# First full version of a conditioned three-tap local-attention residual layer, written in direct Bass with split float32r matmuls and a software pipeline over five engines

A Trainium2 kernel in raw Bass, reviewed for correctness before it was run.

## The reference

~~~python
import numpy as np
import jax
import jax.numpy as jnp
def _softmax(x, axis=-1):
    return jax.nn.softmax(x, axis=axis)
def _gelu(x):
    return jax.nn.gelu(x, approximate=True)
def _silu(x):
    return jax.nn.silu(x)
def _sigmoid(x):
    return jax.nn.sigmoid(x)
def _layernorm(x, axis=-1, eps=1e-05):
    m = jnp.mean(x, axis=axis, keepdims=True)
    v = jnp.var(x, axis=axis, keepdims=True)
    return (x - m) / jnp.sqrt(v + eps)
def _scatter_add(tgt, idx, src, axis=0):
    return tgt.at[idx].add(src)
def _segment_sum(src, seg, n):
    return jax.ops.segment_sum(src, seg, n)
kernel_name = 'mk_cond_resid_d1_seqx_r2_9ccacd'
def setup_inputs(seed: int=0):
    np.random.seed(seed)
    _w = jnp.asarray
    def _rec_inputs():
        import jax
        import jax.numpy as jnp
        _rk = jax.random.key(seed)
        x = -0.000125 + 0.9999 * jax.random.normal(jax.random.fold_in(_rk, 1), (4, 1024, 512), jnp.float32)
        _lenS = 1024 - jax.random.randint(jax.random.fold_in(_rk, 7), (4,), 0, max(1, 1024 // 4) + 1, jnp.int32)
        _lenS2 = 1024 - jax.random.randint(jax.random.fold_in(_rk, 8), (4,), 0, max(1, 1024 // 4) + 1, jnp.int32)
        cond_1024 = 0.00782532 + 1.00527 * jax.random.normal(jax.random.fold_in(_rk, 11), (4, 512), jnp.float32)
        return (x, cond_1024)
    x, cond_1024 = _rec_inputs()
    def _L0_cond_setup():
        import jax, jax.numpy as jnp
        import numpy as np
        NHID = 512
        NHEAD = 16
        HEAD_DIM = 64
        B, L = (8, 2048)
        key = jax.random.key(seed)
        ks = jax.random.split(key, 12)
        s_in = 1.0 / np.sqrt(NHID)
        s_o = 1.0 / np.sqrt(NHEAD * HEAD_DIM)
        return {'x': jax.random.normal(ks[0], (B, L, NHID), dtype=jnp.float32), 'ax': jax.random.normal(ks[1], (B, NHID), dtype=jnp.float32), 'WQ_w': jax.random.normal(ks[2], (NHID, NHEAD * HEAD_DIM), dtype=jnp.float32) * s_in, 'WQ_b': jnp.zeros((NHEAD * HEAD_DIM,), dtype=jnp.float32), 'WK_w': jax.random.normal(ks[3], (NHID, NHEAD * HEAD_DIM), dtype=jnp.float32) * s_in, 'WK_b': jnp.zeros((NHEAD * HEAD_DIM,), dtype=jnp.float32), 'WV_w': jax.random.normal(ks[4], (NHID, NHEAD * HEAD_DIM), dtype=jnp.float32) * s_in, 'WV_b': jnp.zeros((NHEAD * HEAD_DIM,), dtype=jnp.float32), 'WO_w': jax.random.normal(ks[5], (NHEAD * HEAD_DIM, NHID), dtype=jnp.float32) * s_o, 'WO_b': jnp.zeros((NHID,), dtype=jnp.float32)}
    _L0_cond_all = _L0_cond_setup()
    _L0_cond_in = {k: v for k, v in _L0_cond_all.items() if k in ('WQ_w', 'WQ_b', 'WK_w', 'WK_b', 'WV_w', 'WV_b', 'WO_w', 'WO_b')}
    del _L0_cond_all
    return {'x': x, 'cond_1024': cond_1024, 'L0_cond_WQ_w': _L0_cond_in['WQ_w'], 'L0_cond_WQ_b': _L0_cond_in['WQ_b'], 'L0_cond_WK_w': _L0_cond_in['WK_w'], 'L0_cond_WK_b': _L0_cond_in['WK_b'], 'L0_cond_WV_w': _L0_cond_in['WV_w'], 'L0_cond_WV_b': _L0_cond_in['WV_b'], 'L0_cond_WO_w': _L0_cond_in['WO_w'], 'L0_cond_WO_b': _L0_cond_in['WO_b']}
def reference(x, cond_1024, L0_cond_WQ_w, L0_cond_WQ_b, L0_cond_WK_w, L0_cond_WK_b, L0_cond_WV_w, L0_cond_WV_b, L0_cond_WO_w, L0_cond_WO_b):
    import jax
    import jax.numpy as jnp
    def _L0_cond_ref(x, ax, WQ_w, WQ_b, WK_w, WK_b, WV_w, WV_b, WO_w, WO_b):
        import jax, jax.numpy as jnp
        import numpy as np
        NHID = 512
        NHEAD = 16
        HEAD_DIM = 64
        B, L = (8, 2048)
        Bx, Lx, H = x.shape
        nh, d = (NHEAD, HEAD_DIM)
        q = (x @ WQ_w + WQ_b).reshape(Bx, Lx, nh, d)
        k = (x @ WK_w + WK_b).reshape(Bx, Lx, nh, d)
        ak = (ax @ WK_w + WK_b).reshape(Bx, 1, nh, d)
        av = (ax @ WV_w + WV_b).reshape(Bx, 1, nh, d)
        pad_k = jnp.pad(k, ((0, 0), (1, 1), (0, 0), (0, 0)))
        k_shift = jnp.stack([pad_k[:, t:Lx + t] for t in range(3)], axis=3)
        akb = jnp.broadcast_to(ak, (Bx, Lx, nh, d))[:, :, :, None, :]
        avb = jnp.broadcast_to(av, (Bx, Lx, nh, d))[:, :, :, None, :]
        K = jnp.concatenate([akb, k_shift], axis=3)
        V = jnp.concatenate([avb, k_shift], axis=3)
        scores = jnp.einsum('blhd,blhjd->blhj', q, K) / jnp.sqrt(jnp.float32(d))
        alphas = jax.nn.softmax(scores, axis=-1)
        att = jnp.einsum('blhj,blhjd->blhd', alphas, V).reshape(Bx, Lx, nh * d)
        return att @ WO_w + WO_b
    x = x + _L0_cond_ref(x, cond_1024, L0_cond_WQ_w, L0_cond_WQ_b, L0_cond_WK_w, L0_cond_WK_b, L0_cond_WV_w, L0_cond_WV_b, L0_cond_WO_w, L0_cond_WO_b)
    return x
_drawn_inputs = setup_inputs
def setup_inputs(seed=0):
    import zlib
    import numpy as np
    out = dict(_drawn_inputs(seed))
    spreads = {'L0_cond_WQ_b': (0.0, 0.1),
     'L0_cond_WK_b': (0.0, 0.1),
     'L0_cond_WV_b': (0.0, 0.301),
     'L0_cond_WO_b': (0.0, 0.1)}
    factors = {}
    for name, (base, spread) in spreads.items():
        noise = np.random.default_rng([zlib.crc32(name.encode()), seed]).standard_normal(out[name].shape)
        drawn = base * np.exp(spread * noise) if base else spread * noise
        out[name] = jnp.asarray(drawn.astype(out[name].dtype))
    for name, factor in factors.items():
        out[name] = (out[name] * factor).astype(out[name].dtype)
    return out
~~~

## The kernel

A first version; none has passed the check yet.

The kernel gives each of the 128 partitions a run of 32 consecutive tokens, so the three shifted keys of a token are the key tiles of neighbouring steps and no cross-partition shift is needed. Weights, activations and biases are split into a float32r high part and a float32r remainder, and three matmul passes recover near-fp32 accuracy. TensorE projects keys and queries, transposes the attention result and applies the output weights. VectorE does the scores and softmax, ScalarE evacuates PSUM and takes the exponential, and GpSimd makes remainders and sums the weighted taps. The first and last four-step groups are unrolled and the middle runs in `Fori`, with staging buffers reused during start-up to fit SBUF.

~~~python
from contextlib import ExitStack
import concourse.bass as bass
from concourse import mybir
F32 = mybir.dt.float32
F32R = mybir.dt.float32r
ALU = mybir.AluOpType
ACT = mybir.ActivationFunctionType
AX = mybir.AxisListType
P = 128
C = 512
HEADS = 16
HD = 64
CH = HEADS * HD
CK = C // P
HK = CH // P
HALF = 512
TILES = 32
SLOTS = 4
SCALE = HD ** -0.5
TAPS = 4
AUX = TAPS - 1
def build(nc, xT, x, condT, wq, wk, wv, wo, bqk, bv, bo, ident_in, masks_in, out):
    with ExitStack() as ctx:
        def sb(name, shape, dt=F32):
            return ctx.enter_context(nc.sbuf_tensor(name, shape, dt))
        def ps(name, shape):
            return ctx.enter_context(nc.psum_tensor(name, shape, F32))
        def sem(name):
            return ctx.enter_context(nc.semaphore(name))
        wk_hi, wk_lo = sb("wk_hi", [P, CK, CH], F32R), sb("wk_lo", [P, CK, CH], F32R)
        wq_hi, wq_lo = sb("wq_hi", [P, CK, CH], F32R), sb("wq_lo", [P, CK, CH], F32R)
        wo_hi, wo_lo = sb("wo_hi", [P, HK, C], F32R), sb("wo_lo", [P, HK, C], F32R)
        products = sb("products", [P, TAPS, CH])
        weighted = sb("weighted", [P, TAPS, CH])
        keys = sb("keys", [P, SLOTS, CH])
        aux_key = sb("aux_key", [P, CH])
        aux_value = sb("aux_value", [P, CH])
        att = sb("att", [P, CH])
        attT_hi, attT_lo = sb("attT_hi", [P, HK, P], F32R), sb("attT_lo", [P, HK, P], F32R)
        xT_raw = sb("xT_raw", [P, 2, CK, P])
        xT_hi, xT_lo = sb("xT_hi", [P, SLOTS, CK, P], F32R), sb("xT_lo", [P, SLOTS, CK, P], F32R)
        cond_raw = sb("cond_raw", [P, CK, P])
        resid = sb("resid", [P, 2, C])
        out_sb = sb("out_sb", [P, 2, C])
        bo_rows = sb("bo_rows", [P, C])
        ident = sb("ident", [P, P])
        masks = sb("masks", [2, 3, P], F32R)
        low_row = sb("low_row", [2, 1])
        bias = sb("bias", [2, 2, CH], F32R)
        scores = sb("scores", [P, TAPS, HEADS])
        peak = sb("peak", [P, HEADS])
        shifted = sb("shifted", [P, TAPS, HEADS])
        expd = sb("expd", [P, TAPS, HEADS])
        total = sb("total", [P, HEADS])
        inverse = sb("inverse", [P, HEADS])
        alpha = sb("alpha", [P, TAPS, HEADS])
        bqk_raw = keys[0:2, 2:4, :]
        bqk_high = keys[0:2, 0:2, :]
        bv_row = att[0:1, :]
        masks_raw = aux_value[0:2, 0:3 * P].rearrange("q (m n) -> q m n", m=3)
        ones_row = masks_raw[0:1, 0, :]
        cond_hi, cond_lo = xT_hi[:, 3], xT_lo[:, 3]
        ps_k = ps("ps_k", [P, CH])
        ps_q = ps("ps_q", [P, CH])
        ps_t = ps("ps_t", [P, HK, P])
        ps_o = ps("ps_o", [P, C])
        wk_in = [sem(f"wk_in{c}") for c in range(CK)]
        wq_in = [sem(f"wq_in{c}") for c in range(CK)]
        wv_in = sem("wv_in")
        wo_in = [sem(f"wo_in{c}") for c in range(CK)]
        small_in = sem("small_in")
        cond_in = sem("cond_in")
        xT_in = [sem(f"xT_in{s}") for s in range(2)]
        resid_in = [sem(f"resid_in{s}") for s in range(2)]
        stored = [sem(f"stored{s}") for s in range(2)]
        w_hi_ready = sem("w_hi_ready")
        w_lo_ready = sem("w_lo_ready")
        wo_lo_ready = sem("wo_lo_ready")
        bias_hi_ready = sem("bias_hi_ready")
        masks_ready = sem("masks_ready")
        bias_ready = sem("bias_ready")
        rows_set = sem("rows_set")
        cond_hi_ready = sem("cond_hi_ready")
        cond_ready = sem("cond_ready")
        x_hi_ready = sem("x_hi_ready")
        x_ready = sem("x_ready")
        k_half_done = sem("k_half_done")
        k_ready = sem("k_ready")
        av_done = sem("av_done")
        av_ready = sem("av_ready")
        q_done = sem("q_done")
        q_used = sem("q_used")
        scores_ready = sem("scores_ready")
        peak_ready = sem("peak_ready")
        shifted_ready = sem("shifted_ready")
        exp_ready = sem("exp_ready")
        total_ready = sem("total_ready")
        inverse_ready = sem("inverse_ready")
        alpha_ready = sem("alpha_ready")
        weighted_ready = sem("weighted_ready")
        aux_weighted = sem("aux_weighted")
        pair_summed = sem("pair_summed")
        att_ready = sem("att_ready")
        attT_done = sem("attT_done")
        attT_hi_ready = sem("attT_hi_ready")
        attT_ready = sem("attT_ready")
        resid_ready = sem("resid_ready")
        o_done = sem("o_done")
        out_ready = sem("out_ready")
        block = ctx.enter_context(nc.Block())
        def pipeline(eng, step, last):
            for t in range(SLOTS):
                step(0, t)
            with eng.Fori(1, TILES // SLOTS - 1) as i:
                for r in range(SLOTS):
                    step(i, r)
            for t in range(TILES - SLOTS, last + 1):
                step(*divmod(t, SLOTS))
        def bcast_heads(row):
            return row.unsqueeze(2).to_broadcast([P, HEADS, HD])
        def by_head(row):
            return row.rearrange("p (h d) -> p h d", h=HEADS)
        @block.sync
        def _(sp):
            def load_x(u, slot):
                sp.dma_start(xT_raw[:, slot], xT[u]).then_inc(xT_in[slot], 16)
            sp.dma_start(xT_raw[:, 0], xT[0]).then_inc(xT_in[0], 16)
            for c in range(CK):
                sp.dma_start(products[:, c, :], wk[:, c, :]).then_inc(wk_in[c], 16)
            sp.dma_start(bqk_raw, bqk).then_inc(small_in, 16)
            sp.dma_start(masks_raw, masks_in).then_inc(small_in, 16)
            sp.dma_start(xT_raw[:, 1], xT[1]).then_inc(xT_in[1], 16)
            sp.dma_start(cond_raw[:], condT).then_inc(cond_in, 16)
            for c in range(CK):
                sp.dma_start(weighted[:, c, :], wq[:, c, :]).then_inc(wq_in[c], 16)
            sp.wait_ge(x_ready, 1)
            load_x(2, 0)
            sp.dma_start(bv_row, bv).then_inc(small_in, 16)
            sp.dma_start(bo_rows[:], bo).then_inc(small_in, 16)
            sp.dma_start(ident[:], ident_in).then_inc(small_in, 16)
            sp.wait_ge(w_hi_ready, CK)
            sp.wait_ge(w_lo_ready, CK)
            sp.dma_start(products[:], wv).then_inc(wv_in, 16)
            sp.wait_ge(x_ready, 2)
            load_x(3, 1)
            sp.wait_ge(w_hi_ready, 2 * CK)
            sp.wait_ge(w_lo_ready, 2 * CK)
            for c in range(CK):
                sp.dma_start(weighted[:, c, :], wo[:, c, :]).then_inc(wo_in[c], 16)
            def step(i, r):
                t, static = i * SLOTS + r, isinstance(i, int)
                if not (static and t + 4 > TILES + 1):
                    sp.wait_ge(x_ready, t + 3)
                    load_x(t + 4, r % 2)
                if not (static and t < 3):
                    sp.wait_ge(out_ready, t - 2)
                    sp.dma_start(out[:, t - 3, :], out_sb[:, (r + 1) % 2, :]).then_inc(stored[(r + 1) % 2], 16)
                if not (static and not 1 <= t <= TILES):
                    sp.dma_start(resid[:, (r + 1) % 2, :], x[:, t - 1, :]).then_inc(resid_in[(r + 1) % 2], 16)
            pipeline(sp, step, TILES + 2)
            for s in range(2):
                sp.wait_ge(stored[s], 16 * (TILES // 2))
        @block.tensor
        def _(pe):
            def three_passes(dst, hi, lo, w_hi, w_lo, last):
                for lhs, rhs, stop in ((hi, w_hi, False), (hi, w_lo, False), (lo, w_hi, last)):
                    mm = pe.matmul(dst, lhs, rhs, start=False, stop=stop)
                return mm
            def keys_of(hi, lo, mask, seq):
                if not (isinstance(seq, int) and seq == 0):
                    pe.wait_ge(k_ready, seq)
                for n in range(2):
                    cols = slice(n * HALF, (n + 1) * HALF)
                    pe.matmul(ps_k[:, cols], masks[:, mask, :], bias[:, 1, cols], start=True, stop=False)
                    for c in range(CK):
                        mm = three_passes(ps_k[:, cols], hi[:, c, :], lo[:, c, :],
                                          wk_hi[:, c, cols], wk_lo[:, c, cols], c == CK - 1)
                    mm.then_inc(k_half_done, 1)
            def queries_of(t, slot):
                if not (isinstance(t, int) and t == 0):
                    pe.wait_ge(q_used, t)
                for n in range(2):
                    cols = slice(n * HALF, (n + 1) * HALF)
                    pe.matmul(ps_q[:, cols], masks[:, 0, :], bias[:, 0, cols], start=True, stop=False)
                    for c in range(CK):
                        mm = three_passes(ps_q[:, cols], xT_hi[:, slot, c, :], xT_lo[:, slot, c, :],
                                          wq_hi[:, c, cols], wq_lo[:, c, cols], c == CK - 1)
                mm.then_inc(q_done, 1)
            def turn(n):
                pe.wait_ge(att_ready, n + 1)
                if not (isinstance(n, int) and n == 0):
                    pe.wait_ge(attT_ready, n)
                for c in range(HK):
                    mm = pe.transpose(ps_t[:, c, :], att[:, c * P:(c + 1) * P], ident[:])
                mm.then_inc(attT_done, 1)
            def output_of(n):
                pe.wait_ge(attT_ready, n + 1)
                if not (isinstance(n, int) and n == 0):
                    pe.wait_ge(out_ready, n)
                for c in range(HK):
                    for p, (lhs, rhs) in enumerate(((attT_hi, wo_hi), (attT_hi, wo_lo), (attT_lo, wo_hi))):
                        mm = pe.matmul(ps_o[:], lhs[:, c, :], rhs[:, c, :], start=(c == 0 and p == 0),
                                       stop=(c == HK - 1 and p == 2))
                mm.then_inc(o_done, 1)
            pe.wait_ge(masks_ready, 1)
            pe.wait_ge(bias_ready, 1)
            pe.wait_ge(w_lo_ready, CK)
            pe.wait_ge(x_ready, 1)
            keys_of(xT_hi[:, 0], xT_lo[:, 0], 1, 0)
            pe.wait_ge(x_ready, 2)
            keys_of(xT_hi[:, 1], xT_lo[:, 1], 0, 1)
            pe.wait_ge(cond_ready, 1)
            keys_of(cond_hi, cond_lo, 0, 2)
            def values_of_aux():
                pe.wait_ge(wv_in, 16)
                pe.wait_ge(small_in, 16 * 5)
                for n in range(2):
                    cols = slice(n * HALF, (n + 1) * HALF)
                    dst = ps_t.rearrange("p c n -> p (c n)")[:, cols]
                    pe.matmul(dst, ones_row, bv_row[:, cols], start=True, stop=False)
                    for c in range(CK):
                        mm = pe.matmul(dst, cond_raw[:, c, :], products[:, c, cols], start=False, stop=(c == CK - 1))
                mm.then_inc(av_done, 1)
            def step(i, r):
                t, static = i * SLOTS + r, isinstance(i, int)
                if not (static and t >= TILES):
                    pe.wait_ge(x_ready, t + 3)
                    slot = (r + 2) % SLOTS
                    keys_of(xT_hi[:, slot], xT_lo[:, slot], 2 if static and t == TILES - 1 else 0, t + 3)
                if static and t == 0:
                    values_of_aux()
                    pe.wait_ge(w_lo_ready, 2 * CK)
                if not (static and t < 2):
                    turn(t - 2)
                if not (static and t >= TILES):
                    queries_of(t, (r + 1) % SLOTS)
                if static and t == 2:
                    pe.wait_ge(wo_lo_ready, CK)
                if not (static and t < 2):
                    output_of(t - 2)
            pipeline(pe, step, TILES + 1)
        @block.scalar
        def _(act):
            def copy(dst, src):
                return act.activation(dst, src, ACT.Copy)
            def x_high(u, slot, count):
                act.wait_ge(xT_in[slot % 2], 16 * count)
                copy(xT_hi[:, slot], xT_raw[:, slot % 2]).then_inc(x_hi_ready, 1)
            def keys_out(dst, seq):
                for n in range(2):
                    cols = slice(n * HALF, (n + 1) * HALF)
                    act.wait_ge(k_half_done, 2 * seq + n + 1)
                    ins = copy(dst[:, cols], ps_k[:, cols])
                ins.then_inc(k_ready, 1)
            x_high(0, 0, 1)
            for c in range(CK):
                act.wait_ge(wk_in[c], 16)
                copy(wk_hi[:, c, :], products[:, c, :]).then_inc(w_hi_ready, 1)
            act.wait_ge(small_in, 32)
            copy(masks[:], masks_raw).then_inc(masks_ready, 1)
            copy(bqk_high.bitcast(F32R), bqk_raw).then_inc(bias_hi_ready, 1)
            x_high(1, 1, 1)
            act.wait_ge(cond_in, 16)
            copy(cond_hi, cond_raw[:]).then_inc(cond_hi_ready, 1)
            def wq_high(c):
                act.wait_ge(wq_in[c], 16)
                copy(wq_hi[:, c, :], weighted[:, c, :]).then_inc(w_hi_ready, 1)
            act.wait_ge(bias_ready, 1)
            keys_out(keys[:, 0], 0)
            wq_high(0)
            wq_high(1)
            x_high(2, 2, 2)
            keys_out(keys[:, 1], 1)
            wq_high(2)
            wq_high(3)
            keys_out(aux_key, 2)
            def exp_of(t):
                act.wait_ge(shifted_ready, t + 1)
                act.activation(expd[:], shifted[:], ACT.Exp, scale=SCALE).then_inc(exp_ready, 1)
            def step(i, r):
                t, static = i * SLOTS + r, isinstance(i, int)
                if not (static and not 1 <= t <= TILES):
                    exp_of(t - 1)
                if not (static and t >= TILES):
                    if not (static and t < 2):
                        act.wait_ge(weighted_ready, 3 * (t - 1))
                    keys_out(keys[:, (r + 2) % SLOTS], t + 3)
                if static and t == 0:
                    for c in range(CK):
                        act.wait_ge(wo_in[c], 16)
                        copy(wo_hi[:, 2 * c:2 * c + 2, :], weighted[:, c, :].rearrange("p (c n) -> p c n", c=2)).then_inc(w_hi_ready, 1)
                    act.wait_ge(av_done, 1)
                    copy(aux_value[:], ps_t.rearrange("p c n -> p (c n)")).then_inc(av_ready, 1)
                if not (static and t < 2):
                    act.wait_ge(attT_done, t - 1)
                    if not (static and t < 3):
                        act.wait_ge(o_done, t - 2)
                    copy(attT_hi[:], ps_t[:]).then_inc(attT_hi_ready, 1)
                if not (static and t + 3 > TILES + 1):
                    if static and t == 0:
                        act.wait_ge(k_half_done, 6)
                    if static and t == 1:
                        act.wait_ge(k_half_done, 2)
                    if not (static and t < 2):
                        act.wait_ge(q_done, t - 1)
                    x_high(t + 3, (r + 3) % SLOTS, 2 * i + (r + 3) // 2 + 1)
            pipeline(act, step, TILES + 1)
        @block.vector
        def _(dve):
            dve.memset(low_row[:], -1.0).then_inc(rows_set, 1)
            dve.wait_ge(rows_set, 1)
            dve.memset(low_row[0:1, :], 0.0).then_inc(rows_set, 1)
            def low(dst, raw, hi):
                return dve.tensor_tensor(dst, raw, hi.bitcast(F32), ALU.subtract)
            for c in range(CK):
                dve.wait_ge(w_hi_ready, c + 1)
                low(wk_lo[:, c, :], products[:, c, :], wk_hi[:, c, :]).then_inc(w_lo_ready, 1)
            dve.wait_ge(bias_hi_ready, 1)
            dve.wait_ge(rows_set, 2)
            dve.scalar_tensor_tensor(bias[:], bqk_high, low_row[:, 0:1], bqk_raw,
                                     ALU.mult, ALU.add).then_inc(bias_ready, 1)
            for c in range(CK):
                dve.wait_ge(w_hi_ready, CK + c + 1)
                low(wq_lo[:, c, :], weighted[:, c, :], wq_hi[:, c, :]).then_inc(w_lo_ready, 1)
            def scores_of(t, r):
                dve.wait_ge(q_done, t + 1)
                dve.wait_ge(k_ready, t + 4)
                for j in range(TAPS):
                    k = aux_key[:] if j == AUX else keys[:, (r + j) % SLOTS, :]
                    ins = dve.tensor_tensor(products[:, j, :], ps_q[:], k, ALU.mult)
                ins.then_inc(q_used, 1)
                dve.wait_ge(q_used, t + 1)
                dve.tensor_reduce(scores[:], products.rearrange("p j (h d) -> p (j h) d", h=HEADS), AX.X,
                                  ALU.add).then_inc(scores_ready, 1)
                dve.wait_ge(scores_ready, t + 1)
                dve.tensor_reduce(peak[:], scores.rearrange("p j h -> p h j"), AX.X, ALU.max).then_inc(peak_ready, 1)
                dve.wait_ge(peak_ready, t + 1)
                dve.tensor_tensor(shifted[:], scores[:], peak[:].unsqueeze(1).to_broadcast([P, TAPS, HEADS]),
                                  ALU.subtract).then_inc(shifted_ready, 1)
            def weigh(t, r):
                dve.wait_ge(exp_ready, t + 1)
                dve.tensor_reduce(total[:], expd.rearrange("p j h -> p h j"), AX.X, ALU.add).then_inc(total_ready, 1)
                dve.wait_ge(total_ready, t + 1)
                dve.reciprocal(inverse[:], total[:]).then_inc(inverse_ready, 1)
                dve.wait_ge(inverse_ready, t + 1)
                if not (isinstance(t, int) and t == 0):
                    dve.wait_ge(aux_weighted, t)
                dve.tensor_tensor(alpha[:], expd[:], inverse[:].unsqueeze(1).to_broadcast([P, TAPS, HEADS]),
                                  ALU.mult).then_inc(alpha_ready, 1)
                dve.wait_ge(alpha_ready, t + 1)
                if not (isinstance(t, int) and t == 0):
                    dve.wait_ge(att_ready, t)
                for j in range(AUX):
                    dve.tensor_tensor(by_head(weighted[:, j, :]), by_head(keys[:, (r + j) % SLOTS, :]),
                                      bcast_heads(alpha[:, j, :]), ALU.mult).then_inc(weighted_ready, 1)
            def low_attT(n):
                dve.wait_ge(attT_hi_ready, n + 1)
                if not (isinstance(n, int) and n == 0):
                    dve.wait_ge(o_done, n)
                dve.tensor_tensor(attT_lo[:], ps_t[:], attT_hi[:].bitcast(F32), ALU.subtract).then_inc(attT_ready, 1)
            def add_residual(n, slot, sent, first):
                dve.wait_ge(o_done, n + 1)
                dve.wait_ge(resid_ready, n + 1)
                if not first:
                    dve.wait_ge(stored[slot], sent)
                dve.tensor_tensor(out_sb[:, slot, :], ps_o[:], resid[:, slot, :], ALU.add).then_inc(out_ready, 1)
            def step(i, r):
                t, static = i * SLOTS + r, isinstance(i, int)
                if static and t == 0:
                    dve.wait_ge(av_done, 1)
                if not (static and t >= TILES):
                    scores_of(t, r)
                if static and t == 0:
                    dve.wait_ge(w_hi_ready, 3 * CK)
                    dve.wait_ge(wo_lo_ready, CK)
                if not (static and not 2 <= t <= TILES + 1):
                    add_residual(t - 2, r % 2, 16 * (2 * i + r // 2 - 1), static and t < 4)
                if not (static and t >= TILES):
                    weigh(t, r)
                if not (static and not 1 <= t <= TILES):
                    low_attT(t - 1)
            pipeline(dve, step, TILES + 1)
        @block.gpsimd
        def _(pool):
            def low(dst, raw, hi):
                return pool.tensor_tensor(dst, raw, hi.bitcast(F32), ALU.subtract)
            def x_low(u, slot):
                pool.wait_ge(x_hi_ready, u + 1)
                low(xT_lo[:, slot], xT_raw[:, slot % 2], xT_hi[:, slot]).then_inc(x_ready, 1)
            x_low(0, 0)
            x_low(1, 1)
            pool.wait_ge(cond_hi_ready, 1)
            low(cond_lo, cond_raw[:], cond_hi).then_inc(cond_ready, 1)
            x_low(2, 2)
            def step(i, r):
                t, static = i * SLOTS + r, isinstance(i, int)
                if not (static and t + 3 > TILES + 1):
                    x_low(t + 3, (r + 3) % SLOTS)
                if not (static and not 2 <= t <= TILES + 1):
                    slot = r % 2
                    pool.wait_ge(resid_in[slot], 16 * (2 * i + r // 2))
                    pool.tensor_tensor(resid[:, slot, :], resid[:, slot, :], bo_rows[:], ALU.add).then_inc(resid_ready, 1)
                if static and t == 0:
                    for c in range(CK):
                        pool.wait_ge(w_hi_ready, 2 * CK + c + 1)
                        low(wo_lo[:, 2 * c:2 * c + 2, :], weighted[:, c, :].rearrange("p (c n) -> p c n", c=2),
                            wo_hi[:, 2 * c:2 * c + 2, :]).then_inc(wo_lo_ready, 1)
                    pool.wait_ge(av_ready, 1)
                    pool.wait_ge(wo_lo_ready, CK)
                if not (static and t >= TILES):
                    pool.wait_ge(alpha_ready, t + 1)
                    if not (static and t == 0):
                        pool.wait_ge(att_ready, t)
                    pool.tensor_tensor(by_head(weighted[:, AUX, :]), by_head(aux_value[:]),
                                       bcast_heads(alpha[:, AUX, :]), ALU.mult).then_inc(aux_weighted, 1)
                    pool.wait_ge(weighted_ready, 3 * t + 2)
                    pool.tensor_tensor(weighted[:, 0, :], weighted[:, 0, :], weighted[:, 1, :],
                                       ALU.add).then_inc(pair_summed, 1)
                    pool.wait_ge(weighted_ready, 3 * t + 3)
                    pool.wait_ge(aux_weighted, t + 1)
                    pool.tensor_tensor(weighted[:, 2, :], weighted[:, 2, :], weighted[:, AUX, :],
                                       ALU.add).then_inc(pair_summed, 1)
                    pool.wait_ge(pair_summed, 2 * t + 2)
                    if not (static and t == 0):
                        pool.wait_ge(attT_done, t)
                    pool.tensor_tensor(att[:], weighted[:, 0, :], weighted[:, 2, :],
                                       ALU.add).then_inc(att_ready, 1)
            pool.wait_ge(small_in, 16 * 5)
            pipeline(pool, step, TILES + 1)
def kernel(**inputs):
    import numpy as np
    import concourse.bacc as bacc
    from concourse import mybir as mb
    from concourse.bass_utils import run_bass_kernel_spmd as run
    x = np.asarray(inputs["x"])
    batches, length, _ = x.shape
    runs = P // batches
    padded = np.pad(x, ((0, 0), (1, 1), (0, 0)))
    tiles = [padded[:, u:u + length:TILES, :][:, :runs].reshape(P, CK, P).transpose(2, 1, 0) for u in range(TILES + 2)]
    cond = np.repeat(np.asarray(inputs["cond_1024"]), runs, axis=0).reshape(P, CK, P).transpose(2, 1, 0)
    def weight(name, chunks):
        w = np.asarray(inputs[name])
        return w.reshape(chunks, P, w.shape[1]).transpose(1, 0, 2)
    def row(name):
        return np.asarray(inputs[name]).reshape(1, -1)
    masks = np.ones((2, 3, P), np.float32)
    masks[:, 1, 0::runs] = 0.0
    masks[:, 2, runs - 1::runs] = 0.0
    bqk = np.stack([row("L0_cond_WQ_b")[0], row("L0_cond_WK_b")[0]])
    arrays = {
        "xT": np.stack(tiles),
        "x_tokens": x.reshape(P, TILES, C),
        "condT": cond,
        "wq": weight("L0_cond_WQ_w", CK),
        "wk": weight("L0_cond_WK_w", CK),
        "wv": weight("L0_cond_WV_w", CK),
        "wo": weight("L0_cond_WO_w", HK).reshape(P, CK, CH),
        "bqk": np.stack([bqk, bqk]),
        "bv": row("L0_cond_WV_b"),
        "bo": np.broadcast_to(row("L0_cond_WO_b"), (P, C)),
        "ident": np.eye(P, dtype=np.float32),
        "masks": masks,
    }
    arrays = {k: np.ascontiguousarray(v) for k, v in arrays.items()}
    nc = bacc.Bacc("TRN2", target_bir_lowering=False, num_devices=1)
    args = [nc.dram_tensor("in_" + k, v.shape, mb.dt.from_np(v.dtype), kind="ExternalInput").ap() for k, v in arrays.items()]
    xT, x_ap, condT, wq, wk, wv, wo, bqk_ap, bv, bo, ident, masks_ap = args
    out = nc.dram_tensor("out", (P, TILES, C), mb.dt.float32, kind="ExternalOutput").ap()
    build(nc, xT, x_ap, condT, wq, wk, wv, wo, bqk_ap, bv, bo, ident, masks_ap, out)
    got = run(nc, [{"in_" + k: v for k, v in arrays.items()}], core_ids=[0])
    return got.results[0]["out"].reshape(batches, length, C)
~~~

## The check

The check is the build for the chip, then a run in the instruction-level simulator with its race detector on. The run must end, and the outputs must be finite and agree with the reference within bounds. The ways it can end:

A. it passes
B. a data race: two accesses to the same memory (SBUF, PSUM or DRAM) that nothing orders, a PSUM bank conflict among them
C. a semaphore race: a wait that different increments can meet, or an increment or clear that is not ordered with a wait and can change what the wait sees
D. deadlock or hang: instructions wait on each other for ever, whether the build finds the cycle, the simulator stops, or the run times out
E. NaN or inf turns up in an output or on the way
F. wrong values: finite, but they differ from the reference by more than the check allows
G. a read of memory that was never written or still holds another tile's data, or an access out of bounds
H. the build refuses the kernel: no space, an operand or instruction that the hardware rules do not allow, or a check of the builder such as low-precision accumulation
I. the chip stops the program with an error

## The review, before the run

**Least trusted place: `small_in`.** Five SP DMAs add 16 each to this one semaphore: `bqk`, `masks_in`, then `bv`, `bo` and `ident_in`. ScalarE waits part-way with `act.wait_ge(small_in, 32)` and then reads `masks_raw` and `bqk_raw`. The value 32 is meant to say that the first two have landed.

The last three are held back only by `sp.wait_ge(x_ready, 1)`. That count comes from `x_low(0, 0)` on GpSimd, which needs only `x_high(0, 0, 1)`. That call is ScalarE's first work, ahead of the four `wk` copies and ahead of the `small_in` wait. Nothing therefore orders the issue of `bv`, `bo` and `ident` after ScalarE's wait.

Any two of the five transfers can bring the count to 32, for instance `bv` and `bo`. The Trainium skill's DMA page says completion is not FIFO per issuing engine, and that DMAs in flight sharing a semaphore can fill each other's counts. ScalarE could then round stale `masks_raw` or `bqk_raw`. VectorE's `scalar_tensor_tensor` inherits the same weak order through `bias_hi_ready`.

Holding the last three behind `x_ready >= 2` would close it, since `x_high(1, 1, 1)` follows the wait; so would a second semaphore. The later waits for `16 * 5` need all five transfers and are sound.

**Other DMA semaphores.**
- `wk_in`, `wq_in` and `wo_in` have one semaphore per chunk.
- `xT_in`, `resid_in` and `stored` are split by slot. Each next load or store in a slot is issued only after the previous wait has passed (via `x_ready` or `out_ready`).
- Counts agree: `2 * i + (r + 3) // 2 + 1` is u//2+1 for u=t+3. `resid_in` at `2 * i + r // 2` and `stored` at one less are also right. The final `stored` waits are 256 per slot.

**Buffer reuse.**
- `keys` slot (t+2)%4 last held u=t-2, whose last reader is token t-2; `weighted_ready >= 3*(t-1)` covers it. Bias staging in `keys` is released by `bias_ready`.
- `xT_hi` slot for u=t+3 held u=t-1, last read by `queries_of(t-2)`; `q_done >= t-1` covers it. The condition tile in slot 3 is covered by `k_half_done >= 6`.
- `products` holding `wv` is protected by `av_done`. `weighted` holding `wo` is protected by `w_hi_ready >= 12` and `wo_lo_ready >= 4`.
- `att` holding `bv_row` and `aux_value` holding `ones_row` are released through `av_done` and `av_ready`.
- `attT_hi`, `attT_lo`, `out_sb` and `resid` are each ordered by `o_done`, `out_ready` or `stored`.

**PSUM.** 2+2+2+1 = 7 banks are used. ScalarE reads one half of `ps_k` while TensorE writes the other bank. `ps_t`, `ps_q` and `ps_o` are handed over by `attT_ready`, `q_used` and `out_ready`. Each accumulation group opens with one `start=True` over its whole bank.

**Deadlock.** In step t, VectorE's `add_residual(t-2)` needs `output_of(t-2)`, which needs `low_attT(t-2)` from step t-1. `low_attT(t-1)` needs ScalarE step t+1, whose key tile needs only GpSimd's first work in step t. The tail to step 33 and the SP tail to step 34 also close.

**Space and build.** SBUF comes to about 212,164 bytes per partition against about 212,800 usable: tight, but it fits. A smaller doubt is `tensor_reduce` writing `[P, 4, 16]` from a `(j h)`-merged input of 64 groups. The element counts agree.

**Values.** Tile u holds token u-1 of each run. Masks 1 and 2 zero the bias at batch edges, so padded keys are 0. `low_row` gives bias rows hi and raw-hi. Scale, tap order, condition value and residual bias match the reference.

A 0.16, B 0.07, C 0.60, D 0.02, E 0.01, F 0.02, G 0.02, H 0.09, I 0.01

Forecast: C

## The result

The version failed with a semaphore race.

~~~text
SemaphoreRace: Activation (I-1437) waits for semaphore $113 small_in >= 32, which can be met by SP (I-57) (incremented it to 16), SP (I-58) (incremented it to 32) and also by SP (I-68) (incremented it to 64), SP (I-69) (incremented it to 80): on hardware the wait may pass after either.
~~~

## The repair

A later version passed the same check. Against the failing version:

~~~diff
--- before.py
+++ after.py
@@ -69,6 +69,7 @@
         wv_in = sem("wv_in")
         wo_in = [sem(f"wo_in{c}") for c in range(CK)]
         small_in = sem("small_in")
+        late_in = sem("late_in")
         cond_in = sem("cond_in")
         xT_in = [sem(f"xT_in{s}") for s in range(2)]
         resid_in = [sem(f"resid_in{s}") for s in range(2)]
@@ -135,9 +136,9 @@
                 sp.dma_start(weighted[:, c, :], wq[:, c, :]).then_inc(wq_in[c], 16)
             sp.wait_ge(x_ready, 1)
             load_x(2, 0)
-            sp.dma_start(bv_row, bv).then_inc(small_in, 16)
-            sp.dma_start(bo_rows[:], bo).then_inc(small_in, 16)
-            sp.dma_start(ident[:], ident_in).then_inc(small_in, 16)
+            sp.dma_start(bv_row, bv).then_inc(late_in, 16)
+            sp.dma_start(bo_rows[:], bo).then_inc(late_in, 16)
+            sp.dma_start(ident[:], ident_in).then_inc(late_in, 16)
             sp.wait_ge(w_hi_ready, CK)
             sp.wait_ge(w_lo_ready, CK)
             sp.dma_start(products[:], wv).then_inc(wv_in, 16)
@@ -213,7 +214,7 @@
             keys_of(cond_hi, cond_lo, 0, 2)
             def values_of_aux():
                 pe.wait_ge(wv_in, 16)
-                pe.wait_ge(small_in, 16 * 5)
+                pe.wait_ge(late_in, 16 * 3)
                 for n in range(2):
                     cols = slice(n * HALF, (n + 1) * HALF)
                     dst = ps_t.rearrange("p c n -> p (c n)")[:, cols]
@@ -425,7 +426,7 @@
                         pool.wait_ge(attT_done, t)
                     pool.tensor_tensor(att[:], weighted[:, 0, :], weighted[:, 2, :],
                                        ALU.add).then_inc(att_ready, 1)
-            pool.wait_ge(small_in, 16 * 5)
+            pool.wait_ge(late_in, 16 * 3)
             pipeline(pool, step, TILES + 1)
 def kernel(**inputs):
     import numpy as np
~~~

## Which parts matter

Each of these was run through the same check:

- only the part of the repair at lines 72 to 72 (from `cond_in = sem("cond_in")`) of the failing version: failed with a semaphore race, as before
- the repair without its part at lines 138 to 140 (from `sp.dma_start(bv_row, bv).then_inc(small_in, 16)`) of the failing version: failed with a semaphore race, as before
- the repair without its part at lines 216 to 216 (from `pe.wait_ge(small_in, 16 * 5)`) of the failing version: deadlocked ("DeadlockException: Deadlock detected! / simulate(): machine quiescent with 46 timeline(s) still parked — deadlock: /   core 0 I-1479: parked on SemWait { wait: SyncWait { sync_type: semaphore, id: 135, ant_name: Some("av_done"), wait_mode: sem_ge_imm, wait_value: Some(1), wait_reg: None }, receive_overhead_ns: 8 }")
- the repair without its part at lines 428 to 428 (from `pool.wait_ge(small_in, 16 * 5)`) of the failing version: deadlocked ("DeadlockException: Deadlock detected! / simulate(): machine quiescent with 7 timeline(s) still parked — deadlock: /   core 0 I-1486: parked on SemWait { wait: SyncWait { sync_type: semaphore, id: 133, ant_name: Some("k_half_done"), wait_mode: sem_ge_imm, wait_value: Some(9), wait_reg: None }, receive_overhead_ns: 8 }")

## Why

**The fault.** One semaphore, `small_in`, takes 16 from each of five SP transfers. In code order these are `bqk`, `masks_in`, then `bv`, `bo` and `ident_in`, with cumulative totals 16, 32, 48, 64 and 80. ScalarE waits part-way:

`act.wait_ge(small_in, 32)`

It then copies `masks_raw` and `bqk_raw`. The wait is right only if the first two transfers supply the 32.

**Why nothing guarantees that.** The last three transfers are held back on SP only by `sp.wait_ge(x_ready, 1)`.
1. The first `x_ready` comes from `x_low(0, 0)` on GpSimd.
2. That needs only `x_high(0, 0, 1)`, which is ScalarE's first work.
3. ScalarE still has four waits on `wk_in` and four copies before it reaches its `small_in` wait.

SP can therefore issue `bv`, `bo` and `ident_in` while ScalarE's wait is still ahead. Issue order on SP does not fix completion order.

**The message.** The two increments meant for the wait are I-57 (to 16) and I-58 (to 32). The two rivals, I-68 (to 64) and I-69 (to 80), match `bo` and `ident_in` by their totals. The third transfer, `bv`, whose total would be 48, is not named. The text does not say why.

**The repair.** It moves the last three transfers to a new semaphore, `late_in`. `small_in` now receives 32 in all, so `wait_ge(small_in, 32)` can be met only when both transfers have finished. `late_in` receives 48 in all, and both of its waits ask for `16 * 3`. Every wait on these two semaphores now asks for the whole total, so this is a cure and does not merely silence the check.

The old TensorE wait for 80 also covered the mask row that is read as `ones_row`. That order survives: `pe.wait_ge(masks_ready, 1)` comes earlier on TensorE, and ScalarE posts `masks_ready` after its wait for 32.

**What the part runs show.**
- The declaration of `late_in` alone changes nothing: the semaphore race stays.
- Without the moved increments (lines 138 to 140) the race also stays. Moving the increments is what removes it.
- Without line 216, TensorE waits in `values_of_aux` for 80 on a semaphore that stops at 32. That wait stands before the matmul that posts `av_done`. Counting ScalarE's instructions from I-1437, the parked I-1479 is its `act.wait_ge(av_done, 1)` in step 0.
- Without line 428, GpSimd waits for 80 just before `pipeline(pool, step, TILES + 1)`. It has then done `x_low` for tiles 0 to 2 only, so `x_ready` stays at 3. TensorE finishes step 0, which brings `k_half_done` to 8, and parks in step 1 on `x_ready` 4. The parked I-1486 asks for `k_half_done` 9. That is ScalarE's `keys_out` for sequence 4, in step 1.

The two changed waits do not remove the race themselves. They must follow the increments, or the kernel deadlocks. No line of the repair is unrelated.

**Not settled.** The result reports only the race, so it does not show how the outputs of the failing version compare with the reference. Holding the three transfers behind `x_ready >= 2` instead was not run.

## On a chip

It could do harm: ScalarE could pass the wait early and round stale bytes into the masks and the bias, giving wrong keys and queries without an error. The Trainium skill's page "DMA: Bandwidth & Descriptors" says that transfers in flight on a shared semaphore can fill each other's counts, and that this has been seen on trn2 as stale reads. How often this kernel's timing would allow it is not shown.

## The review in hindsight

The review forecast the right letter and named the right wait. The deciding step was to ask what holds back the last three increments. It traced `sp.wait_ge(x_ready, 1)` through `x_low(0, 0)` to `x_high(0, 0, 1)`, and noted that this is "ahead of the four `wk` copies and ahead of the `small_in` wait". That left no order between the late transfers and the wait.

It also separated the partial wait for 32 from the waits for `16 * 5`, which need every increment. The repair removes the partial wait: every wait on `small_in` and `late_in` asks for a whole total.

Its example of two rival transfers was `bv` and `bo`, while the message names the increments to 64 and 80, which match `bo` and `ident_in`. That does not touch the argument. The second semaphore it mentioned is the repair that passed. Its other remedy, `x_ready >= 2`, was not run. The later version passed with everything outside these lines unchanged, which agrees with the parts the review called safe.

## What to carry to other kernels

For each semaphore that several DMAs increment, add up every increment that can arrive before each wait passes. A wait for less than that sum does not by itself show which transfers have landed; check that every DMA the wait is not meant to count is issued after the wait has passed, or after its issuer has waited for all the counted transfers, directly or through the signal of another engine that waited for them, since order on the issuing queue does not make completions arrive in order. When late transfers are split off to their own semaphore, move every wait that counted them in the same edit: leaving either old wait for 80 here turned the race into a deadlock. Check also what else an old wait covered, as the mask row was here, and find the line that still orders it.
